# A change to a kernel

A Trainium2 kernel in raw Bass. Each change is traced through the code before it is run; then its result is given, and at the end why.

## The inputs

From the reference program:

~~~python
kernel_name = 'mk_decoder_preln_d2_seqx_r4_c517d3'
~~~

The reference program's inputs, by name, type and shape:

~~~text
x: float32 [16, 112, 256]
ctx_1024: float32 [16, 375, 256]
mask_Bx1x1xS2_bk0: bool [16, 1, 1, 375]
L0_attn_W_qkvf: float32 [1024, 256]
L0_attn_W_conv: float32 [16, 16, 4]
L0_attn_W_proj: float32 [256, 256]
L0_attn_W_ff1: float32 [256, 1024]
L0_attn_W_ff2: float32 [1024, 256]
L0_attn_ln1_g: float32 [256]
L0_attn_ln1_b: float32 [256]
L0_attn_ln2_g: float32 [256]
L0_attn_ln2_b: float32 [256]
L0_xattn_Wq: float32 [256, 256]
L0_xattn_bq: float32 [256]
L0_xattn_Wk: float32 [256, 256]
L0_xattn_bk: float32 [256]
L0_xattn_Wv: float32 [256, 256]
L0_xattn_bv: float32 [256]
L0_xattn_Wo: float32 [256, 256]
L0_xattn_bo: float32 [256]
L0_xattn_m_k: float32 [1, 64, 256]
L0_xattn_m_v: float32 [1, 64, 256]
L0_ffn_router_w: float32 [8, 256]
L0_ffn_w_fc: float32 [8, 1024, 256]
L0_ffn_w_proj: float32 [8, 256, 1024]
L0_ffn_shared_fc: float32 [1024, 256]
L0_ffn_shared_proj: float32 [256, 1024]
L1_attn_qkv_w: float32 [768, 256]
L1_attn_qkv_b: float32 [768]
L1_attn_out_w: float32 [256, 256]
L1_attn_out_b: float32 [256]
L1_attn_gate_w: float32 [256, 256]
L1_attn_gate_b: float32 [256]
L1_attn_pos_bias: float32 [40, 16]
L1_attn_scale_embed: float32 [40, 16]
L1_attn_if_gain: float32 [16]
L1_xattn_Wq: float32 [256, 256]
L1_xattn_bq: float32 [256]
L1_xattn_Wk: float32 [256, 256]
L1_xattn_bk: float32 [256]
L1_xattn_Wv: float32 [256, 256]
L1_xattn_bv: float32 [256]
L1_xattn_Wo: float32 [256, 256]
L1_xattn_bo: float32 [256]
L1_ffn_clip_x: float32 [1]
L1_ffn_clip_down: float32 [1]
L1_ffn_w_gate: float32 [704, 256]
L1_ffn_w_up: float32 [704, 256]
L1_ffn_w_down: float32 [256, 704]
~~~

## The kernel

This version passes the check below. Parts that the changes do not touch are left out, as marked.

~~~python
from contextlib import ExitStack
import numpy as np
import concourse.bass as bass
from concourse import mybir
F32 = mybir.dt.float32
BF16 = mybir.dt.bfloat16
U8 = mybir.dt.uint8
ALU = mybir.AluOpType
ACT = mybir.ActivationFunctionType
X = mybir.AxisListType.X
P = 128
NB, T, D = 16, 112, 256
# ... lines 13 to 15 left out
H, HD = 16, 16
HG = 4
NG = H // HG
# ... lines 19 to 25 left out
KC = 110
# ... lines 27 to 53 left out
    def after(self, step, k=0):
        return self.sem, step.times(self.per, AHEAD * self.per + k + 1)
# ... lines 56 to 60 left out
    def after(self, step):
        half = At(step.const // 2, [(r, c // 2) for r, c in step.regs])
        return self.sem(step), half.times(16 * self.per, 16 * self.per)
# ... lines 64 to 72 left out
def batch_steps(eng, step):
    step(At(0), mid=False, end=False)
    step(At(1), end=False)
# ... lines 76 to 78 left out
    step(At(NB), now=False)
    step(At(NB + 1), now=False, mid=False)
# ... lines 81 to 115 left out
def layer_norm(nc, stage, ns, psum, averager, src, dst, eps, gb=None):
# ... lines 117 to 186 left out
def perceptrons(nc, stage, psum, hT, accT, w_up, w_down, func, combine=None):
    nx = w_up.shape[0]
    gelu = func == ACT.Gelu
    with Scope(nc, stage) as s:
# ... lines 191 to 203 left out
        added = s.counter("added", 1)
# ... lines 205 to 214 left out
        def _(sp):
            def load(x, weighted):
# ... lines 217 to 222 left out
                if weighted:
                    if x.regs or x.const:
                        sp.wait_ge(*added.after(n - (GROUPS + 1)))
# ... lines 226 to 235 left out
        def _(pe):
            up_ready.start(pe)
            hidden_read.start(pe)
            def step(n, x, u, g, weighted):
# ... lines 240 to 246 left out
                pe.wait_ge(*(added if gelu else part_ready).after(n - 1))
# ... lines 248 to 268 left out
        @block.vector
        def _(dve):
            if not gelu:
                hidden_ready.start(dve)
                part_ready.start(dve)
            added.start(dve)
            def step(n, x, u, g, weighted):
                t = bass.ds(g * G, G)
                if not gelu:
                    for m in range(M8):
                        dve.wait_ge(*act_done.after(n, m))
                        dve.wait_ge(*hidden_read.after(n - 1, m))
                        nc.vector.tensor_tensor(hidden[:, m], relu[:, m % 2], relu[:, m % 2], ALU.mult).then_inc(hidden_ready.sem, 1)
                dve.wait_ge(*hidden_read.after(n, M8 - 1))
                dve.wait_ge(*added.after(n - 1))
                both = psum[:, 4:4 + C, 0:G]
                if gelu:
                    nc.vector.tensor_tensor(accT[:, :, t], accT[:, :, t], both, ALU.add).then_inc(added.sem, 1)
                    return
                if weighted:
                    dve.wait_ge(*weighed.after(x))
                    w = weight[:, u, t].unsqueeze(1).broadcast_to([P, C, G])
                    nc.vector.tensor_tensor(part[:], both, w, ALU.mult).then_inc(part_ready.sem, 1)
                    dve.wait_ge(*part_ready.after(n))
                    nc.vector.tensor_tensor(accT[:, :, t], accT[:, :, t], part[:], ALU.add).then_inc(added.sem, 1)
                else:
                    nc.vector.tensor_tensor(accT[:, :, t], accT[:, :, t], both, ALU.add).then_inc(part_ready.sem, 1)
                    dve.wait_ge(*part_ready.after(n))
                    dve.sem_inc(added.sem, 1)
            perceptron_steps(dve, step)
def add_into(nc, stage, dst, src):
    with Scope(nc, stage) as s:
        block = s.block()
        @block.vector
        def _(dve):
            nc.vector.tensor_tensor(dst[:], dst[:], src[:], ALU.add)
class Units:
    def __init__(self, s, units):
        self.all = units
        self.bank = {name: b for name, b, _ in units}
        self.reader = {name: eng for name, _, eng in units}
        self.made = s.counter("product_made", len(units))
        self.order = {name: k for k, (name, _, _) in enumerate(units)}
        self.read = {}
        for eng in ("act", "dve"):
            named = [name for name, _, e in units if e == eng]
            read = s.counter(f"product_read_by_{eng}", len(named)) if named else None
            self.read.update((name, (read, k)) for k, name in enumerate(named))
    def start_reads(self, eng, which):
        for sig in {sig for name, (sig, _) in self.read.items() if self.reader[name] == which}:
            sig.start(eng)
    def after_made(self, name, n):
        return self.made.after(n, self.order[name])
    def after_read(self, name, n):
        sig, k = self.read[name]
        return sig.after(n, k)
    def bank_before(self, name):
# ... lines 326 to 340 stand in the diff
    NS = 8 if memory else NG
    NT = H if memory else NG
    KEYS = NKEY if memory else T
# ... lines 344 to 350 stand in the diff
    with Scope(nc, stage) as s:
        hb = s.sb("hb", [P, 2, C, T])
        ctx = s.sb("ctx", [P, 2, C, NCTX]) if ctxT is not None else None
        qT = s.sb("qT", [P, 2, NG, T])
        kT = s.sb("kT", [P, 2, NG, NCTX + MEM if memory else T])
        v = s.sb("v", [P, 2, CHUNKS, H, 32])
        rowmax = s.sb("rowmax", [T, 2, H])
        negmax = s.sb("negmax", [T, 2, H]) if memory else None
        probs = s.sb("probs", [T, 2, H, KEYS])
        turned = s.sb("turned", [P, 4, 4, T])
        mixT = s.sb("mixT", [P, 2, NG * T])
        rden = s.sb("rden", [P, 2, NG * T])
        names = [x for x in w if x not in ("m_k", "m_v")]
        wt = {x: s.sb(x, list(w[x][1])) for x in names}
        if future:
            fT = s.sb("fT", [P, 2, C, T])
            qm = s.sb("qm", [T, 2, D])
            upT = s.sb("upT", [P, 2, C, FUT, T])
            vf = s.sb("vf", [T, 2, FUT, D])
            qk = s.sb("qk", [T, FUT, D])
            fscore = s.sb("fscore", [T, 2, FUT, H])
            fmax = s.sb("fmax", [T, 2, H])
            fprob = s.sb("fprob", [T, 2, FUT, H])
            weighted = s.sb("weighted", [T, FUT, D])
            fmix = s.sb("fmix", [T, 2, H, 32])
        if offset:
            factor = s.sb("factor", [T, 2, H, T])
            bias = s.sb("bias", [T, H, T])
        if memory:
            mk = s.sb("mk", [P, NG, MEM])
            mv = s.sb("mv", [MEM, H, HD])
            mvs = s.sb("mvs", [MEM, H, 32])
        units = Units(s, UNITS[kind])
        n_in = 1 + (ctxT is not None) + offset
        inputs = s.loads("inputs_loaded", n_in)
        factors = s.loads("factors_loaded", 1)
        scored = s.counter("scored", NS)
        maxed = s.counter("maxed", NS)
        shifted = s.counter("shifted", NS)
        probs_ready = s.counter("probs_ready", NS)
        tile_turned = s.counter("tile_turned", NT)
        turned_act = s.counter("turned_copied_by_act", NT // 2)
        turned_dve = s.counter("turned_copied_by_dve", NT // 2)
        mixed_in = s.counter("mixed_in", NT)
        dve_step = s.counter("dve_step", 6) if future else s.counter("scaled", NS) if offset else None
        biased = s.counter("biased", NS) if offset else None
        mix_copied = s.counter("mix_copied", 1)
        spread = s.counter("denominators_spread", 1)
        logged = s.counter("denominators_logged", 1)
        inverted = s.counter("denominators_inverted", 1)
        normed = s.counter("mix_normed", 1)
        gated = s.counter("mix_gated", 1) if offset else normed
        projected = s.counter("projected", 1)
        added = s.counter("added", 1)
        max_with_future = s.counter("max_with_future", NS) if future else None
        fexp = s.counter("future_exps", 1) if future else None
        ready = s.chain("ready")
        with nc.Block() as block:
            @block.sync
            def _(sp):
                for x in names:
                    ready.inc(sp.dma_start(wt[x][:], w[x][0]), 16)
                if offset:
                    ready.inc(sp.dma_start(bias[:], skewed["bias"]), 16)
                if memory:
# ... lines 416 to 419 left out
            def _(dve):
                nc.vector.memset(v[:], 1.0)
                if future:
                    nc.vector.memset(fmix[:], 1.0)
                if memory:
                    nc.vector.memset(probs[:, :, :, NKEY - 1:NKEY], 0.0)
                    nc.vector.memset(mvs[:], 1.0)
        if memory:
            with nc.Block() as block:
                @block.vector
                def _(dve):
                    for u in range(2):
                        nc.vector.tensor_scalar(kT[:, u, :, S2:S2 + MEM], mk[:], HD ** 0.5, None, ALU.mult)
                    nc.vector.tensor_scalar(mvs[:, :, 0:HD], mv[:], MEM ** 0.5, None, ALU.mult)
            with nc.Block() as block:
                @block.sync
                def _(sp):
                    first = S2 - 3 * KC
                    for u in range(2):
                        ready.inc(sp.dma_start(v[first:first + MEM, u, 3], mvs[:]), 16)
                    sp.wait_ge(ready.sem, ready.n)
        def slot_heads(j):
            return [2 * j, 2 * j + 1] if memory else [HG * c + j for c in range(NG)]
        def heads_view(ap, j):
            return ap[:, 2 * j:2 * j + 2] if memory else ap.rearrange("p (c j) -> p j c", j=HG)[:, j]
        def turn_tiles(i):
            if memory:
                return [(i, c) for c in range(4)]
            return [(HG * c + i, 0) for c in range(NG)]
        def last_slot(i):
            return i // 2 if memory else i
        block = s.block()
        @block.sync
        def _(sp):
            with sp.Fori(0, NB // 2) as i:
                for u in range(2):
                    n = At(u, [(i, 2)])
                    sp.wait_ge(*units.after_made(units.all[-1][0], n - 2))
                    sp.dma_start(hb[:, u], hT[:, :, tok(n)]).then_inc(inputs.sem(n), 16)
                    if ctxT is not None:
                        src = ctxT[bass.ds(n.times(1), 1)].rearrange("o (c p) s -> p (o c) s", p=P)[:, :, 0:NCTX]
                        sp.dma_start(ctx[:, u], src).then_inc(inputs.sem(n), 16)
                    if offset:
                        start = sp.snap(n.times(H * T * T, T - 1))
                        sp.wait_ge(*dve_step.after(n - 2, NS - 1))
                        src = bass.AP(skewed["dram"].tensor, start, [[T - 1, T], [T * T, H], [1, T]])
                        sp.dma_start(factor[:, u], src).then_inc(factors.sem(n), 16)
                        sp.dma_start(qT[:, u], qT_all[:, :, tok(n)]).then_inc(inputs.sem(n), 16)
        @block.tensor
        def _(pe):
            for x in (units.made, scored, tile_turned, mixed_in, spread, projected):
                x.start(pe)
            src_kv = ctx if ctxT is not None else hb
            def product(parts):
                for out, terms in parts:
                    for k, (a, b) in enumerate(terms):
                        mm = nc.tensor.matmul(out, a, b, start=k == 0, stop=k == len(terms) - 1)
                mm.then_inc(units.made.sem, 1)
            def front(n):
                u = n.parity
                pe.wait_ge(*inputs.after(n))
                for name, b, _ in units.all:
                    before = units.bank_before(name)
# ... lines 483 to 490 stand in the diff
                        product([(out[:, g * T:(g + 1) * T],
                                           [(wt["w" + name][:, c, g * P:(g + 1) * P], src[:, u, c, 0:T]) for c in range(C)])
                                          for g in range(NG)])
                    elif memory and name[0] == "k":
                        g = int(name[1])
                        product([(out[:, 0:S2], [(wt["wk"][:, c, g * P:(g + 1) * P], ctx[:, u, c, :]) for c in range(C)]
                                           + [(const["maskrow"][0:1, :], const["masked"][0:1, bass.ds(n.times(S2), S2)])])])
                    elif memory and name[0] == "v":
                        k0 = int(name[1]) * KC
                        rows = min(KC, S2 - k0)
                        product([(out[0:rows, 0:D], [(ctx[:, u, c, k0:k0 + rows], wt["wv"][:, c, :]) for c in range(C)])])
                    elif name == "v":
                        product([(out[0:T, 0:D], [(src_kv[:, u, c, 0:T], wt["wv"][:, c, :]) for c in range(C)])])
                    elif name == "f":
                        product([(out[:, m * T:(m + 1) * T],
                                           [(wt["wf"][:, c, m * P:(m + 1) * P], hb[:, u, c, :]) for c in range(C)]) for m in range(C)])
                    elif name == "qm":
                        product([(out[0:T, 0:D], [(hb[:, u, c, :], wt["wqm"][:, c, :]) for c in range(C)])])
                    elif name[:2] == "up":
                        m = int(name[2])
                        if m == 0:
                            pe.wait_ge(*units.after_read("f", n))
                        product([(out[:, f * T:(f + 1) * T], [(wt["conv"][:, f, :], fT[:, u, m, :])]) for f in range(FUT)])
                    else:
                        if name == "kf0":
                            pe.wait_ge(*units.after_read("up1", n))
                        half = int(name[2])
                        wx = wt["wkm" if name[0] == "k" else "wv"]
                        product([(out[0:T, f * D:(f + 1) * D],
                                           [(upT[:, u, c, 2 * half + f, :], wx[:, c, :]) for c in range(C)]) for f in range(2)])
            def scores(n, j):
                u = n.parity
                if j == 0:
                    for name in ("q", "k", "k3"):
                        if name in units.reader:
                            pe.wait_ge(*units.after_read(name, n))
                if memory:
                    pe.wait_ge(*probs_ready.after(n if j >= 2 else n - 1, (j - 2) % NS))
                    for b, h in enumerate(slot_heads(j)):
                        r = 32 * (h % HG)
                        mm = nc.tensor.matmul(psum[0:T, 2 * (j % 2) + b, 0:S2 + MEM], qT[r:r + 32, u, h // HG, :], kT[r:r + 32, u, h // HG, :], start=True, stop=True)
                else:
                    pe.wait_ge(*(dve_step if offset else shifted).after(n - 1, j))
                    if not offset:
                        nc.tensor.matmul(psum[0:T, j, 0:G], identb[0:T, 0:T], maskb[:], start=True, stop=False, skip_group_check=True)
                    for c, h in enumerate(slot_heads(j)):
                        r = 32 * j
# ... lines 538 to 558 stand in the diff
                        for g in range(NG):
                            nc.tensor.matmul(psum[:, 7, g * T:(g + 1) * T], fmix[:, u, HG * g:HG * (g + 1)].rearrange("p h e -> p (h e)"),
                                             ident[0:T, 0:T], start=g == 0, stop=False, skip_group_check=True)
                wait_for = turned_act if i % 2 == 0 else turned_dve
                pe.wait_ge(*wait_for.after(n, i // 2))
                for k, (h, c) in enumerate(turn_tiles(i)):
                    g, r = h // HG, 32 * (h % HG)
                    mm = nc.tensor.matmul(psum[r:r + 32, 7, g * T:(g + 1) * T], v[0:KR, u, c, h, :], turned[0:KR, i % 4, k, :],
                                          start=c == 0 and not future, stop=c == CHUNKS - 1, skip_group_check=future)
                mm.then_inc(mixed_in.sem, 1)
            def spread_denominators(n, last):
                pe.wait_ge(*units.after_read(units.last_in(6), At(NB - 1) if last else n + 2))
                pe.wait_ge(*added.after(n - 1))
                pe.wait_ge(*mix_copied.after(n))
                nc.tensor.matmul(psum[:, 6, 0:NG * T], const["spreader"][:], mixT[:, n.parity], start=True, stop=True).then_inc(spread.sem, 1)
            def output(n):
                pe.wait_ge(*gated.after(n))
                pe.wait_ge(*inverted.after(n))
                for m in range(C):
                    for g in range(NG):
                        mm = nc.tensor.matmul(psum[:, 6, m * T:(m + 1) * T], wt["wo"][:, g, m * P:(m + 1) * P], mixT[:, n.parity, g * T:(g + 1) * T],
                                              start=g == 0, stop=g == NG - 1)
                mm.then_inc(projected.sem, 1)
            def step(n, now=True, mid=True, end=True):
# ... lines 583 to 602 stand in the diff
            units.start_reads(act, "act")
            for x in [probs_ready, turned_act, mix_copied, logged, inverted] + ([fexp] if future else []):
                x.start(act)
            nc.scalar.preload_act_table_set("natural_log_exp_and_others")
            def read(name, n, out, in_, **how):
                act.wait_ge(*units.after_made(name, n))
                nc.scalar.activation(out, in_, ACT.Identity if "bias" in how else ACT.Copy, **how).then_inc(units.read[name][0].sem, 1)
            def front(n):
                u = n.parity
                for name, b, eng in units.all:
                    if eng != "act":
                        continue
                    if memory:
                        if name == "k0":
                            act.wait_ge(*scored.after(n - 2, NS - 1))
                        g = int(name[1])
                        read(name, n, kT[:, u, g, 0:S2], psum[:, b, 0:S2], bias=wt["bk"][:, g:g + 1])
                        continue
                    if name == "q":
                        act.wait_ge(*scored.after(n - 2, NS - 1))
                        read(name, n, qT[:, u], psum[:, b, 0:G].rearrange("p (g t) -> p g t", g=NG), scale=HD ** -0.5)
                    elif name == "k":
                        read(name, n, kT[:, u], psum[:, b, 0:G].rearrange("p (g t) -> p g t", g=NG))
                    elif name == "f":
                        act.wait_ge(*units.after_made("vf1", n - 2))
                        read(name, n, fT[:, u], psum[:, b, 0:C * T].rearrange("p (c t) -> p c t", c=C))
                    elif name == "v":
                        act.wait_ge(*mixed_in.after(n - 2, NT - 1))
                        read(name, n, v[0:T, u, 0, :, 0:HD], psum[0:T, b, 0:D].rearrange("p (h d) -> p h d", h=H))
                    elif name == "qm":
                        act.wait_ge(*units.after_read("kf1", n - 2))
                        read(name, n, qm[:, u], psum[0:T, b, 0:D])
                    elif name[:2] == "up":
                        read(name, n, upT[:, u, int(name[2])], psum[:, b, 0:G].rearrange("p (f t) -> p f t", f=FUT))
                    else:
                        if name == "vf0":
                            act.wait_ge(*dve_step.after(n - 2, 4))
                        k = int(name[2])
                        read(name, n, vf[:, u, 2 * k:2 * k + 2], psum[0:T, b, :].rearrange("p (f d) -> p f d", f=2))
            def exps(n, j):
                u = n.parity
                if memory:
                    act.wait_ge(*shifted.after(n, j))
                    act.wait_ge(*tile_turned.after(n - 2, 2 * j + 1))
                    for b, h in enumerate(slot_heads(j)):
                        e = nc.scalar.activation(probs[:, u, h, 0:S2 + MEM], psum[0:T, 2 * (j % 2) + b, 0:S2 + MEM], ACT.Exp, bias=negmax[:, u, h:h + 1], scale=scale)
                else:
                    act.wait_ge(*shifted.after(n, j))
                    x = probs[:, u, j * NG:(j + 1) * NG, :]
                    e = nc.scalar.activation(x, x, ACT.Exp, scale=scale)
                e.then_inc(probs_ready.sem, 1)
            def copy_turned(n, i):
                act.wait_ge(*tile_turned.after(n, i))
                act.wait_ge(*mixed_in.after(n if i >= 4 else n - 1, (i - 4) % NT))
                nc.scalar.copy(turned[0:KR, i % 4], psum[0:KR, 4 + i % 2, 0:G].rearrange("p (k t) -> p k t", k=4)).then_inc(turned_act.sem, 1)
            def invert(n):
                u = n.parity
                act.wait_ge(*spread.after(n))
                act.wait_ge(*normed.after(n - 2))
                nc.scalar.activation(rden[:, u], psum[:, 6, 0:NG * T], ACT.Ln).then_inc(logged.sem, 1)
                act.wait_ge(*logged.after(n))
                nc.scalar.activation(rden[:, u], rden[:, u], ACT.Exp, scale=-1.0).then_inc(inverted.sem, 1)
            def step(n, now=True, mid=True, end=True):
                if now:
                    front(n)
                for j in range(NS):
                    if mid:
# ... lines 670 to 679 stand in the diff
                    nc.scalar.activation(fprob[:, n.parity], fscore[:, n.parity], ACT.Exp).then_inc(fexp.sem, 1)
                if mid:
                    act.wait_ge(*mixed_in.after(n - 1, NT - 1))
                    act.wait_ge(*projected.after(n - 3))
                    nc.scalar.copy(mixT[:, (n - 1).parity], psum[:, 7, 0:NG * T]).then_inc(mix_copied.sem, 1)
            batch_steps(act, step)
        @block.vector
        def _(dve):
            units.start_reads(dve, "dve")
            for x in [maxed, shifted, turned_dve, added] + ([dve_step, max_with_future] if future else []) + ([dve_step, biased] if offset else []):
                x.start(dve)
            def read(name, n, out, in_, other, op=ALU.add):
                dve.wait_ge(*units.after_made(name, n))
                nc.vector.tensor_tensor(out, in_, other, op).then_inc(units.read[name][0].sem, 1)
            def front(n):
                u = n.parity
                for name, b, eng in units.all:
                    if eng != "dve":
                        continue
                    if name in ("q", "k"):
                        dve.wait_ge(*scored.after(n - 2, NS - 1))
                        dst = qT if name == "q" else kT
                        bb = wt["b" + name][:].unsqueeze(2).broadcast_to([P, NG, T])
                        read(name, n, dst[:, u], psum[:, b, 0:G].rearrange("p (g t) -> p g t", g=NG), bb)
                    elif name[0] == "v":
                        dve.wait_ge(*mixed_in.after(n - 2, NT - 1))
                        c = int(name[1]) if memory else 0
                        rows = min(KC, S2 - c * KC) if memory else T
                        read(name, n, v[0:rows, u, c, :, 0:HD], psum[0:rows, b, 0:D].rearrange("p (h d) -> p h d", h=H),
                             wt["bv"][0:rows, :].rearrange("p (h d) -> p h d", h=H))
                    else:
                        if name == "kf0":
                            dve.wait_ge(*units.after_read("qm", n))
                            dve.wait_ge(*dve_step.after(n - 1, 0))
                        k = int(name[2])
                        read(name, n, qk[:, 2 * k:2 * k + 2], psum[0:T, b, :].rearrange("p (f d) -> p f d", f=2),
                             qm[:, u].unsqueeze(1).broadcast_to([T, 2, D]), ALU.mult)
                if future:
                    dve.wait_ge(*units.after_read("kf1", n))
                    dve.wait_ge(*dve_step.after(n - 2, 2))
                    dve.wait_ge(*fexp.after(n - 2))
                    nc.vector.tensor_reduce(fscore[:, u], qk[:].rearrange("p f (h d) -> p f h d", d=HD), X, ALU.add).then_inc(dve_step.sem, 1)
                    dve.wait_ge(*dve_step.after(n, 0))
                    dve.wait_ge(*max_with_future.after(n - 2, NS - 1))
                    nc.vector.tensor_reduce(fmax[:, u], fscore[:, u].rearrange("p f h -> p h f"), X, ALU.max).then_inc(dve_step.sem, 1)
            def shift(n, j):
                u = n.parity
                dve.wait_ge(*scored.after(n, j))
                mx = heads_view(rowmax[:, u], j)
                if memory:
                    nc.vector.tensor_reduce(mx, psum[0:T, 2 * (j % 2):2 * (j % 2) + 2, 0:S2 + MEM], X, ALU.max).then_inc(maxed.sem, 1)
                    dve.wait_ge(*maxed.after(n, j))
                    dve.wait_ge(*probs_ready.after(n - 2, j))
                    nc.vector.tensor_scalar(heads_view(negmax[:, u], j), mx, -scale, None, ALU.mult).then_inc(shifted.sem, 1)
                    return
                x = probs[:, u, j * NG:(j + 1) * NG, :]
                src = psum[0:T, j, 0:G].rearrange("p (c s) -> p c s", c=NG)
                dve.wait_ge(*tile_turned.after(n - 2, j))
                if offset:
                    f = factor[:, u].rearrange("p (c j) s -> p j c s", j=HG)[:, j]
                    bj = bias[:].rearrange("p (c j) s -> p j c s", j=HG)[:, j]
                    if j == 0:
                        dve.wait_ge(*factors.after(n))
                    nc.vector.scalar_tensor_tensor(x, f, 1.0, src, ALU.add, ALU.mult).then_inc(dve_step.sem, 1)
                    dve.wait_ge(*dve_step.after(n, j))
                    nc.vector.scalar_tensor_tensor(x, x, HD ** -0.5, bj, ALU.mult, ALU.add).then_inc(biased.sem, 1)
                    dve.wait_ge(*biased.after(n, j))
                    src = x
                nc.vector.tensor_reduce(mx, src, X, ALU.max).then_inc(maxed.sem, 1)
                dve.wait_ge(*maxed.after(n, j))
                if future:
                    dve.wait_ge(*dve_step.after(n, 1))
                    nc.vector.tensor_tensor(mx, mx, heads_view(fmax[:, u], j), ALU.max).then_inc(max_with_future.sem, 1)
                    dve.wait_ge(*max_with_future.after(n, j))
                nc.vector.tensor_tensor(x, src, mx.unsqueeze(2).broadcast_to([T, NG, T]), ALU.subtract).then_inc(shifted.sem, 1)
            def copy_turned(n, i):
                dve.wait_ge(*tile_turned.after(n, i))
                dve.wait_ge(*mixed_in.after(n if i >= 4 else n - 1, (i - 4) % NT))
                nc.vector.tensor_copy(turned[0:KR, i % 4], psum[0:KR, 4 + i % 2, 0:G].rearrange("p (k t) -> p k t", k=4)).then_inc(turned_dve.sem, 1)
            def future_centered(n):
                u = n.parity
                dve.wait_ge(*max_with_future.after(n, NS - 1))
                nc.vector.tensor_tensor(fscore[:, u], fscore[:, u], rowmax[:, u].unsqueeze(1).broadcast_to([T, FUT, H]), ALU.subtract).then_inc(dve_step.sem, 1)
            def future_mix(n):
                u = n.parity
                dve.wait_ge(*fexp.after(n))
                dve.wait_ge(*units.after_read("vf1", n))
                dve.wait_ge(*dve_step.after(n - 1, 5))
                dve.wait_ge(*mixed_in.after(n - 2, 0))
                nc.vector.tensor_reduce(fmix[:, u, :, HD:HD + 1].rearrange("p h e -> p (h e)"), fprob[:, u].rearrange("p f h -> p h f"), X, ALU.add).then_inc(dve_step.sem, 1)
                w4 = weighted[:].rearrange("p f (h d) -> p (f h) d", d=HD)
                v4 = vf[:, u].rearrange("p f (h d) -> p (f h) d", d=HD)
                p4 = fprob[:, u].rearrange("p f h -> p (f h)").unsqueeze(2).broadcast_to([T, FUT * H, HD])
                nc.vector.tensor_tensor(w4, v4, p4, ALU.mult).then_inc(dve_step.sem, 1)
                dve.wait_ge(*dve_step.after(n, 4))
                nc.vector.tensor_reduce(fmix[:, u, :, 0:HD], weighted[:].rearrange("p f (h d) -> p h d f", d=HD), X, ALU.add).then_inc(dve_step.sem, 1)
            def add_output(n):
                dve.wait_ge(*projected.after(n))
                out = psum[:, 6, 0:C * T].rearrange("p (c t) -> p c t", c=C)
                if future:
                    nc.vector.tensor_tensor(accT[:, :, tok(n)], accT[:, :, tok(n)], out, ALU.add).then_inc(added.sem, 1)
                    return
                for c in range(C):
                    a = nc.vector.scalar_tensor_tensor(accT[:, c, tok(n)], out[:, c], wt["bo"][:, c:c + 1], accT[:, c, tok(n)], ALU.add, ALU.add)
                a.then_inc(added.sem, 1)
            def step(n, now=True, mid=True, end=True):
# ... lines 786 to 799 stand in the diff
                    future_mix(n)
            batch_steps(dve, step)
        @block.gpsimd
        def _(pool):
            normed.start(pool)
            if offset:
                gated.start(pool)
            def normalise(n):
                u = n.parity
                pool.wait_ge(*inverted.after(n))
                nc.gpsimd.tensor_tensor(mixT[:, u], mixT[:, u], rden[:, u], ALU.mult).then_inc(normed.sem, 1)
                if offset:
                    pool.wait_ge(*normed.after(n))
                    m = mixT[:, u].rearrange("p (g t) -> p g t", g=NG)
                    nc.gpsimd.tensor_tensor(m, m, gateT[:, :, tok(n)], ALU.mult).then_inc(gated.sem, 1)
            with pool.Fori(0, NB // 2) as i:
                for u in range(2):
                    normalise(At(u, [(i, 2)]))
def offset_factors(nc, psum, w, hT, qT_all, gateT, skewed):
    with Scope(nc, "prep") as s:
        names = ("wq", "bq", "gate_w", "gate_b", "gain", "rel")
        wt = {x: s.sb(x, list(w[x][1])) for x in names}
        loaded = s.chain("weights_loaded")
        with nc.Block() as block:
            @block.sync
            def _(sp):
                for x in names:
                    loaded.inc(sp.dma_start(wt[x][:], w[x][0]), 16)
                sp.wait_ge(loaded.sem, loaded.n)
        made = s.counter("made", 2 * NG)
        q_read = s.counter("queries_read", NG)
        gate_read = s.counter("gates_read", NG)
        gained = s.counter("gained", NG)
        with nc.Block() as block:
            @block.tensor
            def _(pe):
                made.start(pe)
                with pe.Fori(0, GROUPS) as g:
                    n, t = At(0, [(g, 1)]), bass.ds(g * G, G)
                    for k in range(2 * NG):
                        if k < NG:
                            pe.wait_ge(*q_read.after(n - 1, k))
                            lhs = wt["wq"][:, :, k * P:(k + 1) * P]
                        else:
                            pe.wait_ge(*gate_read.after(n - 1, k - NG))
                            lhs = wt["gate_w"][:, :, (k - NG) * P:(k - NG + 1) * P]
                        for c in range(C):
                            mm = nc.tensor.matmul(psum[:, k, 0:G], lhs[:, c], hT[:, c, t], start=c == 0, stop=c == C - 1)
                        mm.then_inc(made.sem, 1)
            @block.scalar
            def _(act):
                gate_read.start(act)
                nc.scalar.preload_act_table(ACT.Sigmoid)
                with act.Fori(0, GROUPS) as g:
                    n, t = At(0, [(g, 1)]), bass.ds(g * G, G)
                    for k in range(NG):
                        act.wait_ge(*made.after(n, NG + k))
# ... lines 857 to 882 left out
        def bank(u, j):
# ... lines 884 to 899 left out
        def _(pe):
            product.start(pe)
            for pair in batches(pe):
                for n in pair:
                    u = n.parity
                    pe.wait_ge(*queries.after(n))
                    for j in range(NG):
                        pe.wait_ge(*(odd if j % 2 else even).after(n - 2, j // 2))
                        r = slice(32 * j, 32 * j + 32)
                        for c in range(NG):
                            mm = nc.tensor.matmul(bank(u, j)[:, c * T:(c + 1) * T], qb[r, u, c, :], wt["rel"][r, :], start=True, stop=True)
# ... lines 911 to 915 left out
        def _(act):
            even.start(act)
            for pair in batches(act):
                for n in pair:
                    wait_stored(act, n)
                    for j in (0, 2):
                        act.wait_ge(*product.after(n, j))
                        nc.scalar.copy(head_rows(n.parity, j), bank(n.parity, j).rearrange("p (c s) -> p c s", c=NG)).then_inc(even.sem, 1)
        @block.vector
        def _(dve):
            odd.start(dve)
            for pair in batches(dve):
                for n in pair:
                    wait_stored(dve, n)
                    for j in (1, 3):
                        dve.wait_ge(*product.after(n, j))
                        nc.vector.tensor_copy(head_rows(n.parity, j), bank(n.parity, j).rearrange("p (c s) -> p c s", c=NG)).then_inc(odd.sem, 1)
# ... lines 933 to 999 left out
def quantised(nc, psum, const, w, hT, accT):
# ... lines 1001 to 1004 left out
    with Scope(nc, "quant") as s:
# ... lines 1006 to 1023 left out
        both = s.sb("both", [P, 2 * NT_])
# ... lines 1025 to 1051 left out
        with nc.Block() as block:
            @block.vector
            def _(dve):
# ... lines 1055 to 1058 left out
                for rows, a, col, _ in pieces():
                    last = nc.vector.tensor_reduce(wmax[0:rows, col:col + 1], a, X, ALU.max, apply_absolute_value=True)
                link(last)
# ... lines 1062 to 1173 left out
        added = s.counter("added", 1)
# ... lines 1175 to 1183 left out
        def _(dve):
            clipped.start(dve)
            rounded.start(dve)
            added.start(dve)
            with dve.Fori(0, GROUPS) as g:
# ... lines 1189 to 1199 left out
                a.then_inc(added.sem, 1)
        @block.tensor
        def _(pe):
            down_used.start(pe)
            with pe.Fori(0, GROUPS) as g:
                n = At(0, [(g, 1)])
                pe.wait_ge(*added.after(n - 1))
# ... lines 1207 to 1211 left out
def decoder(nc, a, out, stages=6):
    with ExitStack() as stack:
        def sb(name, shape, dt=F32):
            return stack.enter_context(nc.sbuf_tensor(name, shape, dt))
        psum = stack.enter_context(nc.psum_tensor("psum", [P, 8, 512], F32))
# ... lines 1217 to 1235 left out
        with nc.Block() as block:
            @block.sync
            def _(sp):
                for dst, src in ((xT[:], a["xT"].rearrange("(c p) t -> p c t", p=P)), (ident[:], a["ident"]), (spreader[:], a["spreader"]), (maskf[:], a["causal"]),
# ... lines 1240 to 1266 left out
        with nc.sbuf_tensor("yT", [P, C, TOK], F32) as yT:
            layer_norm(nc, "n0", ns, psum, averager, xT, yT, eps)
            layer_norm(nc, "n1", ns, psum, averager, yT, hT, eps, ln1)
            attention(nc, "a0", "future", psum, const,
# ... lines 1271 to 1275 left out
        if stages > 1:
            layer_norm(nc, "n3", ns, psum, averager, xT, hT, eps)
            attention(nc, "x0", "memory", psum, const,
# ... lines 1279 to 1286 left out
        if stages > 3:
            layer_norm(nc, "n5", ns, psum, averager, xT, hT, eps)
            with nc.sbuf_tensor("qT_all", [P, NG, TOK], F32) as qT_all, nc.sbuf_tensor("gateT", [P, NG, TOK], F32) as gateT:
# ... lines 1290 to 1293 left out
                attention(nc, "a1", "offset", psum, const,
# ... lines 1295 to 1297 left out
        if stages > 4:
            layer_norm(nc, "n6", ns, psum, averager, xT, hT, eps)
            attention(nc, "x1", "causal", psum, const,
# ... lines 1301 to 1322 left out
def laid_out(i):
# ... lines 1324 to 1330 left out
    f["causal"] = np.where(np.arange(T)[None, :] <= np.arange(T)[:, None], 0.0, NEG).astype(np.float32)
# ... lines 1332 to 1382 left out
~~~

## The check

Each version is built for the chip and then run in the instruction-level simulator with its race detector on. The run must end, and the outputs must be finite and agree with the reference within bounds. A version can fail by a data race, a semaphore race, a deadlock, NaN or inf, wrong values, a read of memory that it has not written, or a refusal by the build. The simulator fills memory that was never written with NaN and refuses most reads of bytes that still belong to an earlier tile. The race detector takes semaphore waits and drains, with what follows from them, as order. Queue order serves between TensorE's matmuls and transposes, except in the row-tile case below; on another engine it does not order a compute instruction's write after an earlier compute instruction's read, whatever the distance. It also counts as data races, when nothing orders them, two engines on one PSUM bank and 32-partition quadrant, reads included; two matmuls from different row tiles of one tiling mode into one bank and quadrant; and two Pool instructions in which different Q7 cores both read or both write the same 16 partitions, the cores being counted from each operand's start partition. A wait on an engine's compute instruction covers its earlier compute instructions. Most reads of SBUF or PSUM bytes last written under another tensor's name are refused, padding included.

## Change 1, to the kernel above

~~~diff
--- before.py
+++ after.py
@@ -326,15 +326,15 @@
         before = [u for u, b, _ in self.all[:self.order[name]] if b == self.bank[name]]
         return before[-1] if before else None
     def last_in(self, bank):
-        return [u for u, b, _ in self.all if b == bank][-1]
+        return ([None] + [u for u, b, _ in self.all if b == bank])[-1]
 UNITS = {
-    "future": [("q", 6, "act"), ("k", 7, "act"), ("f", 6, "act"), ("v", 7, "act"), ("qm", 6, "act"),
-               ("up0", 7, "act"), ("up1", 6, "act"), ("kf0", 7, "dve"), ("kf1", 6, "dve"),
-               ("vf0", 7, "act"), ("vf1", 6, "act")],
-    "memory": [("q", 6, "dve")] + [(f"k{g}", 7 - g % 2, "act") for g in range(NG)]
-              + [(f"v{g}", 7 - g % 2, "dve") for g in range(4)],
-    "offset": [("k", 6, "dve"), ("v", 7, "dve")],
-    "causal": [("q", 6, "dve"), ("k", 7, "dve"), ("v", 6, "dve")],
+    "future": [("q", 6, "act"), ("f", 4, "act"), ("k", 5, "act"), ("qm", 6, "act"), ("up0", 4, "act"),
+               ("up1", 5, "act"), ("v", 6, "act"), ("kf0", 4, "dve"), ("kf1", 5, "dve"),
+               ("vf0", 6, "act"), ("vf1", 4, "act")],
+    "memory": [("q", 6, "dve"), ("k0", 4, "act"), ("k1", 5, "act"), ("k2", 6, "act"), ("k3", 4, "act"),
+               ("v0", 5, "dve"), ("v1", 6, "dve"), ("v2", 4, "dve"), ("v3", 5, "dve")],
+    "offset": [("k", 6, "dve"), ("v", 4, "dve")],
+    "causal": [("q", 6, "dve"), ("k", 4, "dve"), ("v", 5, "dve")],
 }
 def attention(nc, stage, kind, psum, const, w, hT, accT, ctxT=None, qT_all=None, gateT=None, skewed=None):
     memory, future, offset = kind == "memory", kind == "future", kind == "offset"
@@ -344,7 +344,6 @@
     KR = KC if memory else T
     CHUNKS = NKEY // KC if memory else 1
     NCTX = S2 if memory else T
-    SPREAD_SLOT = 1
     OUT_SLOT = NS - 1 if not memory else 4
     scale = 1.0 if future or offset else HD ** -0.5
     ident, identb, maskb = const["ident"], const["identb"], const["maskb"]
@@ -483,8 +482,7 @@
                     if before:
                         pe.wait_ge(*units.after_read(before, n))
                     else:
-                        pe.wait_ge(*units.after_read(units.last_in(b), n - 1))
-                        pe.wait_ge(*(mix_copied.after(n - 2) if b == 7 else added.after(n - 3)))
+                        pe.wait_ge(*(added.after(n - 3) if b == 6 else (turned_act if b == 4 else turned_dve).after(n - 2, NT // 2 - 1)))
                     out = psum[:, b]
                     if name in ("q", "k") and not (name == "k" and memory):
                         src = hb if name == "q" else src_kv
@@ -538,21 +536,22 @@
                         mm = nc.tensor.matmul(psum[0:T, j, c * T:(c + 1) * T], qT[r:r + 32, u, c, :], kT[r:r + 32, u, c, :],
                                               start=offset, stop=True, skip_group_check=not offset)
                 mm.then_inc(scored.sem, 1)
-            def turn(n, i):
+            def turn(n, i, last):
                 u = n.parity
+                if i < 2 and not last and units.last_in(4 + i):
+                    pe.wait_ge(*units.after_read(units.last_in(4 + i), n + 1))
                 pe.wait_ge(*probs_ready.after(n, last_slot(i)))
                 pe.wait_ge(*(turned_act if i % 2 == 0 else turned_dve).after(n if i >= 2 else n - 1, ((i - 2) % NT) // 2))
                 for k, (h, c) in enumerate(turn_tiles(i)):
                     col = h if memory else i * NG + k
                     mm = nc.tensor.transpose(psum[0:KR, 4 + i % 2, k * T:(k + 1) * T], probs[:, u, col, c * KR:(c + 1) * KR], ident[0:T, 0:T])
                 mm.then_inc(tile_turned.sem, 1)
-            def mix(n, i, last):
+            def mix(n, i):
                 u = n.parity
                 if i == 0:
                     for name in ("v", "v3"):
                         if name in units.reader:
                             pe.wait_ge(*units.after_read(name, n))
-                    pe.wait_ge(*units.after_read(units.last_in(7), n if last else n + 1))
                     pe.wait_ge(*mix_copied.after(n - 1))
                     if future:
                         pe.wait_ge(*dve_step.after(n, 5))
@@ -583,20 +582,20 @@
                 if now:
                     front(n)
                 for j in range(NS):
-                    if end and j == SPREAD_SLOT:
+                    if now:
+                        scores(n, j)
+                    if end and j == 0:
                         spread_denominators(n - 2, not now)
                     if end and j == OUT_SLOT:
                         output(n - 2)
                     if mid:
                         for i in range(j * NT // NS, (j + 1) * NT // NS):
-                            turn(n - 1, i)
+                            turn(n - 1, i, not now)
                             if i >= 2:
-                                mix(n - 1, i - 2, not now)
-                    if now:
-                        scores(n, j)
+                                mix(n - 1, i - 2)
                 if mid:
-                    mix(n - 1, NT - 2, not now)
-                    mix(n - 1, NT - 1, not now)
+                    mix(n - 1, NT - 2)
+                    mix(n - 1, NT - 1)
             batch_steps(pe, step)
         @block.scalar
         def _(act):
@@ -670,10 +669,10 @@
                         for i in range(j * NT // NS, (j + 1) * NT // NS):
                             if i % 2 == 0:
                                 copy_turned(n - 1, i)
-                    if end and j == SPREAD_SLOT:
-                        invert(n - 2)
                     if now:
                         exps(n, j)
+                    if end and j == 0:
+                        invert(n - 2)
                 if now and future:
                     act.wait_ge(*dve_step.after(n, 2))
                     act.wait_ge(*dve_step.after(n - 2, 4))
@@ -786,14 +785,14 @@
                 if now:
                     front(n)
                 for j in range(NS):
+                    if now:
+                        shift(n, j)
                     if mid:
                         for i in range(j * NT // NS, (j + 1) * NT // NS):
                             if i % 2:
                                 copy_turned(n - 1, i)
                     if end and j == OUT_SLOT:
                         add_output(n - 2)
-                    if now:
-                        shift(n, j)
                 if now and future:
                     future_centered(n)
                 if now and future:
~~~

### Trace

1. The hunks in order.
 - `last_in`: returns None for a bank without a unit.
 - `UNITS`: products move from banks 6/7 to banks 4/5/6. Future: q6 f4 k5 qm6 up0:4 up1:5 v6 kf0:4 kf1:5 vf0:6 vf1:4. Memory, offset and causal move likewise.
 - `SPREAD_SLOT` is removed; spread and invert go to j == 0.
 - PE `front`: a bank's first unit now waits `added.after(n - 3)` (bank 6), `turned_act.after(n - 2, ...)` (bank 4) or `turned_dve.after(n - 2, ...)` (bank 5). The wait `after_read(last_in(b), n - 1)` is gone.
 - `turn` gains `last` and, for i < 2, a wait on the read of the last unit in bank 4 + i at n + 1. `mix` loses its bank-7 wait on units.
 - PE `step`: scores come first, then spread, output, turn, mix.
 - ACT `step`: `invert` follows `exps`.
 - DVE `step`: `shift` comes first.

2. `last_in`. Offset has k in bank 6 and v in bank 4, so `last_in(5)` is None and `units.last_in(4 + i)` is falsy for i = 1; the wait is skipped. No offset product uses bank 5. `spread_denominators` asks for `last_in(6)`, which exists in all four kinds (vf0, k2 or v1, k, q). In memory it is v1. This closes.

3. Reuse of banks inside one `front`. In future, `bank_before` gives f→up0→kf0→vf1 in bank 4, k→up1→kf1 in bank 5 and q→qm→v→vf0 in bank 6, each with `after_read(before, n)`. ACT reads in the order q, f, k, qm, up0, up1, v, vf0, vf1, and DVE reads kf0 then kf1. The kf0 product waits for the up1 read, and the kf0 read waits for the qm read, which is earlier on ACT. No cycle appears, and within one batch the banks are ordered.

4. Middle trip, say n = 6, with question: who orders the first unit of each bank behind the previous batch's last reader?
 - Bank 4: f(6) waits `turned_act.after(4, 1)`, the copies of batch 4 made in step 5. Each such copy follows `turn(4, 0)`, which waited `after_read("vf1", 5)`. So vf1(5) has been read.
 - Bank 5: `turned_dve.after(4, 1)` follows `turn(4, 1)`, which waited for kf1(5). Closed.
 - Bank 6: `added.after(3)` follows spread(3), which in step 5 waited `after_read("vf0", 5)`. Closed.
 The direct wait was therefore replaced by a chain through turn and spread of the preceding step.

5. First trips: does that chain exist for batch 0? `batch_steps` begins with `step(At(0), mid=False, end=False)`, then `step(At(1), end=False)`. In step 0 PE runs front(0) and scores(0, 0..3); with `mid` and `end` false there is neither turn nor spread. So the new waits inside `turn` and the wait in `spread_denominators` are not executed between front(0) and front(1).

6. front(1) starts with q in bank 6. Its `bank_before` is None and b == 6, so the wait is `added.after(-2)`. `after` gives `AHEAD * per + k + 1` offset by step × per: with per = 1 this is AHEAD − 2 + 1 = AHEAD − 1. The counters are started ahead so that such negative steps pass (the body of `start` is left out, but the printed code depends on this, for instance `shifted.after(n - 1, j)` in scores(0)). No batch −2 exists that could increment it. The wait passes without any event of batch 0.

7. What was in bank 6 last? vf0(0), read by ACT: `read(name, n, vf[:, u, 2 * k:2 * k + 2], psum[0:T, b, :]...)`. Is that read ordered before q(1) by any other wait that PE passes after making vf0(0)?
 - vf1(0): `after_read("kf0", 0)`, a DVE read that depends on qm, not on vf0.
 - scores(0, 0): `after_read("q", 0)` and `after_read("k", 0)`. Both are early ACT reads, counts 1 and 3 of its list, before vf0; they cover only earlier ACT instructions.
 - scores(0, j): `shifted.after(-1, j)`, passing at once.
 - front(1): `inputs.after(1)`. The load of hb[1] waits `after_made("vf1", -1)`, passing at once; ctx, where it is loaded, comes on the same queue with no further wait.
 Nothing reaches ACT's vf0(0) read. The q(1) matmuls write `psum[:, 6, g * T:(g + 1) * T]`, quadrants 0 to 3, and the ACT read covers partitions 0 to 111 of the same bank. The Trainium skill's PSUM page says TensorE writing while ScalarE reads one bank and quadrant is a collision that hardware does not arbitrate. The pair is unordered.

8. Same trip, other banks. f(1) in bank 4 waits `turned_act.after(-1, 1)`, passing, against vf1(0) read by ACT. k(1) in bank 5 waits `turned_dve.after(-1, 1)`, passing, against kf1(0) read by DVE. Both are open by themselves in the same way. The removed line `after_read(units.last_in(b), n - 1)` was what ordered these at n = 1.

9. n = 2: q(2) in bank 6 waits `added.after(-1)`, passing, and step 1 has no spread. But `turn(0, 0)` in step 1 waits `after_read("vf1", 1)`, and ACT reads vf0(1) before vf1(1), so that wait covers it. In this stage only n = 1 is open.

10. Last trips. In step NB, `turn(NB - 1, i)` has last = True and skips the wait; `turn(NB - 2, i)` in step NB − 1 already waited for batch NB − 1. Spread with last uses At(NB − 1). Closed.

11. Could the reordering hang first? In memory, scores(n, j) for j ≥ 2 waits `probs_ready.after(n, j - 2)`. ACT's exps(n, j − 2) comes after `copy_turned(n - 1, 2j - 4)`, whose turn PE issued at slot j − 2, and that copy needs `mixed_in` index 2j − 8, issued still earlier. DVE's shift precedes its copy in the same slot, matching PE's scores before turn. Output at slot 3 (4 in memory) waits for invert, which ACT issues after exps(n, 0); that needs shift(n, 0), first on DVE. spread precedes it on PE. No cycle is found.

12. `mix` without the unit wait: bank 7 no longer holds products, and `mix_copied.after(n - 1)` orders it behind ACT's copy of bank 7. Closed.

13. Weighing. The unordered pair of step 7 sits in the first attention, kind future, at its second batch, and no wait on any schedule orders it. It precedes the later stages. Overwritten values could follow from it, but the bank conflict is the first thing that a detector of unordered accesses meets. The forecast is a data race between PE's q(1) and ACT's read of vf0(0), or its neighbours in banks 4 and 5.

Verdict before the run: it fails with a data race (chance of passing: 5 in 100).

### Result

The version failed with a data race.

~~~text
PsumBankConflict: PSUM bank conflict (core 0): PE WRITE(psum) and the earlier Activation READ(psum) both use PSUM bank 6, partitions 0-31, and nothing orders them: the earlier instruction is Activation instruction #40 and engine PE is only synchronized with Activation instructions through #39.
Prior Instruction I-1273 : ACT Activation wait:S[a0_product_made]>=54 out=[dt.float32@a0_vf_set:[[2048, 112], [1, 512]]] in=[dt.float32@psum_set+3072:[[4096, 112], [1, 512]], 0, 1, 0] func=ActivationFunctionType.Copy  update:S[a0_product_read_by_act]++1
Current Instruction I-616 :  PE Matmult wait:S[a0_added]>=3 out=[dt.float32@psum_set+3072:[[4096, 128], [1, 112]]] in=[dt.float32@a0_hb_set+224:[[448, 128], [1, 112]], dt.float32@a0_wq_set:[[1024, 128], [1, 128]]] start_tensor_calc=True stop_tensor_calc=False tile_size=(128, 128) tile_position=(0, 0) 
~~~

## Trying a fix

Step 7 found this fault. Activation #40, I-1273, is its read of vf0(0) from bank 6; I-616 is PE's q(1), whose S[a0_added]>=3 is `added.after(n - 3)` at n = 1. PE is synchronized only through Activation #39. Step 8's banks 4 and 5 need the same cure.

~~~diff
--- before.py
+++ after.py
@@ -483,4 +483,5 @@
                         pe.wait_ge(*units.after_read(before, n))
                     else:
+                        pe.wait_ge(*units.after_read(units.last_in(b), n - 1))
                         pe.wait_ge(*(added.after(n - 3) if b == 6 else (turned_act if b == 4 else turned_dve).after(n - 2, NT // 2 - 1)))
                     out = psum[:, b]
~~~

Each bank's first product now follows its last unit's read of the previous batch, so banks 4, 5 and 6 close at n = 1 in all four kinds. At n = 0 the count lies within the counter's start. Those reads belong to the previous step's `front` on ACT or DVE and need nothing of the new batch, so no cycle appears. The new banks and slots are kept. What remains is a second fault in the reordered steps that the first one hid. Chance of passing: 88 in 100.

The patched version passed the check.

The two runs bear out that bank 6's first product needed, at n = 1, a wait for the read at n - 1; the patched version was not run on a chip. The line cures the fault and keeps the new banks and slots, giving up only the direct wait's removal; from n = 2 it repeats order that `turn` already gives. Waits for the last reads of the three banks, placed before `front(At(1))` alone, should also serve; in the future kind that takes one wait on ACT (`vf1`) and one on DVE (`kf1`). That form was not run. That the n = 0 count passes rests on `start`, left out. No run tested bank 4 or 5 alone.

## Why change 1 failed

The rule, in the check and the message: two engines on one PSUM bank and quadrant need an order. Before the change PE's `front` waited directly for the previous batch's last read of the bank. A run on the chip could go wrong if the two accesses overlap in time: the Trainium skill's PSUM page says such collisions raise an error and return wrong data, and late reads could also see `q` in place of `vf0`.

The trace in hindsight. The forecast was right, and by the reported pair. Steps 5 to 7 decided it, and they hold. Step 7 looks only at waits after the `vf0` product. That product itself waits for the `v` read through `bank_before`, which likely explains "through #39"; that read precedes ACT's read of `vf0` and does not order it.

Step 6 rested on the left-out body of `start`; the message's wait of 3, failing to order the pair, supports it. Step 8's further pairs, bank 4 (`f` against `vf1`) and bank 5 (`k` against `kf1`), were not reported by a run; the added line covers them too, since it applies to every bank's first unit. The no-deadlock finding of step 11 agrees with the patched version, which keeps that order and passed.

To carry over. When a direct wait on a PSUM bank's last reader is replaced by a chain through later pipeline stages, run the prologue steps in which those stages are switched off, and check that some wait still reaches that reader.
